# A change to a kernel

A Trainium2 kernel in raw Bass. Each change is traced through the code before it is run; then its result is given, and at the end why.

## The inputs

From the reference program:

~~~python
kernel_name = 'mk_seq_postln_d1_jaxref_r4_b46bf4'
~~~

The reference program's inputs, by name, type and shape:

~~~text
L0_attn_x: float32 [2, 2048, 256]
L0_attn_w_qkv: float32 [768, 256]
L0_attn_w_o: float32 [256, 256]
L0_attn_ln1_g: float32 [256]
L0_attn_ln1_b: float32 [256]
L0_attn_ln2_g: float32 [256]
L0_attn_ln2_b: float32 [256]
L0_attn_mlp_w1: float32 [1024, 256]
L0_attn_mlp_b1: float32 [1024]
L0_attn_mlp_w2: float32 [256, 1024]
L0_attn_mlp_b2: float32 [256]
L0_ffn_wqkv: float32 [2, 256, 1536]
L0_ffn_q_scale: float32 [2, 64]
L0_ffn_k_scale: float32 [2, 64]
L0_ffn_wo: float32 [2, 512, 256]
L0_ffn_ln_g: float32 [2, 256]
L0_ffn_ln_b: float32 [2, 256]
L0_ffn_w1: float32 [2, 256, 1364]
L0_ffn_b1: float32 [2, 1364]
L0_ffn_w2: float32 [2, 682, 256]
L0_ffn_b2: float32 [2, 256]
~~~

## The kernel

This version passes the check below. Parts that the changes do not touch are left out, as marked.

~~~python
from contextlib import ExitStack
import concourse.bass as bass
import numpy as np
from concourse import mybir
F32 = mybir.dt.float32
F32R = mybir.dt.float32r
I32 = mybir.dt.int32
ALU = mybir.AluOpType
ACT = mybir.ActivationFunctionType
AX = mybir.AxisListType
P = 128
B, SEQ, D = 2, 2048, 256
TOK = B * SEQ
NCH = TOK // P
U = 4
ITERS = NCH // U
KD = D // P
# ... lines 18 to 26 left out
class Attention:
    def __init__(self, heads, dim, rows, row_step):
# ... lines 29 to 37 left out
        self.WCOLS = KD * self.QKV + self.KO * D
# ... lines 39 to 43 left out
class Mlp:
    def __init__(self, hidden, gated, turns, z_banks, first_z_banks, early):
# ... lines 46 to 55 left out
        self.WCOLS = KD * self.IN + self.NF * D
MLP_A = Mlp(4 * D, False, (0, 4, 5, 6, 7, 3), (1, 2), (0, 1), 4)
MLP_B = Mlp(int(D * 4 * 2 / 3), True, (0, 2, 6, 7, 1, 3), (4, 5), (0, 2), 2)
WA = max(ATT_A.WCOLS, ATT_B.WCOLS)
WM = max(MLP_A.WCOLS, MLP_B.WCOLS)
A_FIRST, A_LAST = -4, NCH + 2
def a_chunk(n):
    return 0 <= n < NCH
# ... lines 64 to 66 left out
    before, now = (n - 1) % 3, n % 3
# ... lines 68 to 84 left out
def build(nc, io):
# ... lines 86 to 90 left out
    with ctx:
# ... lines 92 to 95 left out
        psum = ctx.enter_context(nc.psum_tensor("psum", [P, 8, 512], F32))
        bank = [psum[:, i, :] for i in range(8)]
        work = bank[0:3]
        scores = bank[3:5]
        probs_t = bank[5:7]
        heads_out = bank[7]
# ... lines 102 to 121 left out
        g_h32 = sbuf("g_h32", [P, KD, GT])
        g_h_hi, g_h_lo = sbuf("g_h_hi", [P, KD, GT], F32R), sbuf("g_h_lo", [P, KD, GT], F32R)
# ... lines 124 to 176 left out
        wm_raw = sbuf("wm_raw", [P, MLP_A.WCOLS], at=a_ctx)
# ... lines 178 to 201 left out
        SA = sems("a", """load0 load1 load2 load3 res0 res1 store0 store1 params phase_set
            ln_step ln_rstd z_ready xt_ready h32_ready h_hi h_lo
            projected v_copied qk_twice stack_t kt_hi kt_lo qt_rounded qt_ready
            scores_ready max_ready exp_ready pt_ready pt_copied select_ready pv_done head_copied
            out_steps o_ready o_hi o_lo y_ready""")
        SB = sems("b", """load0 load1 load2 load3 res0 res1 store0 store1 params
# ... lines 208 to 210 left out
            inv_ready inv_wide inv_spread r_copied o_scaled o_hi o_lo wo_ready y_ready""")
        mlp_names = """load0 load1 old0 old1 store out_store params stats aggr var rstd z_ready xt_ready h32_ready h_hi h_lo h_lo_pool
            in_ready gate_ready hid_ready u_hi u_lo_dve u_lo_pool y_ready y_added res_ready
            f_sum f_stats f_var f_rstd fin_ready"""
        MA = sems("ma", " ".join(n for n in mlp_names.split() if n not in ("hid_ready", "u_lo_pool", "out_store")))
        MB = sems("mb", mlp_names)
        def mlp_behind(layer):
            return (MLP_A, MA) if layer == 0 else (MLP_B, MB)
# ... lines 219 to 228 left out
        def sp_attention_a(sp):
# ... lines 230 to 235 left out
            def store(n):
                sp.wait_ge(S["y_ready"], n + 1)
# ... lines 238 to 253 left out
            for s in range(A_FIRST, A_LAST):
# ... lines 255 to 261 left out
                if s == 2 * U + 8:
                    for i in range(2):
                        sp.wait_ge(S[f"store{i}"], 16 + 16 * U)
                    sp_mlp(sp, MLP_A, MA, None, opening=True)
            for i in range(2):
                sp.wait_ge(S[f"store{i}"], 16 + 16 * (NCH // 2))
        def sp_attention(sp, layer, opening=False):
# ... lines 269 to 278 left out
            def store(n):
                sp.wait_ge(S["y_ready"], g0 + n + 1)
# ... lines 281 to 316 left out
        def sp_mlp(sp, c, S, layer, opening=False):
            def token_rows(ap, start, cols=slice(0, D), n=GT):
                return ap[start:start + n, cols].rearrange("(c p) d -> p c d", p=P)
            def load_old(t_local, slot):
                sp.dma_start(g_old[slot][:], token_rows(io["x"] if c is MLP_A else x_state, t_local * GT)).then_inc(
                    S[f"old{slot}"], 16)
            def load(t_local, slot):
                s = S[f"load{slot}"]
                halves = [g_in[slot][:, :, i, :] for i in range(3)]
                if c is MLP_A:
# ... lines 327 to 337 left out
            def store(t_local, t):
                sp.wait_ge(S["fin_ready"], t + 1)
                if c is MLP_A:
# ... lines 341 to 345 left out
            if opening == "last":
# ... lines 347 to 351 left out
                at = SEQ if c is MLP_A else (layer + 1) * (TOK + P) + SEQ
                sp.dma_start(x_state_sh[at:at + 1, :], zero_row[0:1, 1, :]).then_inc(zero_rows_stored, 16)
                return
            if opening:
# ... lines 356 to 359 left out
                if c is MLP_A:
# ... lines 361 to 390 left out
                sp.wait_ge(S["store"], base * n + n * NGRP)
                return
            else:
                for half in range(2):
                    sp.wait_ge(S["fin_ready"], base + NGRP + half)
                    sp.dma_start(token_rows(io["out"], (NGRP - 1) * GT + half * 2 * P, n=2 * P),
                                 g_fin[:, 2 * half:2 * half + 2, :]).then_inc(S["out_store"], 16)
            sp.wait_ge(S["out_store"], base * 16 + 16 * NGRP + 32)
        @block.sync
        def _(sp):
            for e in range(2):
                sp.sem_inc(SA[f"store{e}"], 16)
                sp.sem_inc(SB[f"store{e}"], 32)
            sp.sem_inc(MA["store"], 32)
            sp.sem_inc(MB["store"], 32)
            sp.sem_inc(MB["out_store"], 16)
            sp_attention_a(sp)
            sp.wait_ge(first_zero_stored, 16 * (LAYERS + 2))
            sp_mlp(sp, MLP_A, MA, None)
            for layer in range(LAYERS):
                sp_attention(sp, layer)
# ... lines 412 to 418 stand in the diff
            return nc.tensor.matmul(out, a_lo, b_hi, start=False, stop=last)
        def pe_attention_a(pe):
            c, S = ATT_A, SA
            W0, W1, W2, O = bank[0], bank[1], bank[2], bank[3]
            wqkv_hi = wa_hi[:, 0:KD * c.QKV].rearrange("p (k n) -> p k n", k=KD)
            wqkv_lo = wa_lo[:, 0:KD * c.QKV].rearrange("p (k n) -> p k n", k=KD)
            wo_hi = wa_hi[:, KD * c.QKV:c.WCOLS].rearrange("p (k n) -> p k n", k=c.KO)
            wo_lo = wa_lo[:, KD * c.QKV:c.WCOLS].rearrange("p (k n) -> p k n", k=c.KO)
            def transpose_z(m):
                pe.wait_ge(S["z_ready"], m + 1)
                if m > 0:
                    pe.wait_ge(S["h32_ready"], m)
                if a_chunk(m - 2):
                    pe.wait_ge(S["qt_ready"], m - 1)
                if a_chunk(m - 4):
                    pe.wait_ge(S["o_ready"], 2 * (m - 4) + 2)
                for k in range(KD):
                    mm = nc.tensor.transpose(W1[:, k * P:k * P + P], z[:, k * P:k * P + P], ident[:])
                mm.then_inc(S["xt_ready"], 1)
            def project(out, c0, w):
                for k in range(KD):
                    mm = product3(out[:, 0:w], h_hi[:, k * P:k * P + P], h_lo[:, k * P:k * P + P],
                                  wqkv_hi[:, k, c0:c0 + w], wqkv_lo[:, k, c0:c0 + w], k == 0, k == KD - 1)
                return mm
            def project_qk(n):
# ... lines 444 to 447 left out
                if n > 0:
                    pe.wait_ge(S["kt_lo"], n)
                project(W0, 0, 512).then_inc(S["projected"], 1)
            def project_v(n):
                pe.wait_ge(S["h32_ready"], min(n + 2, NCH))
                if n > 0:
                    pe.wait_ge(S["qt_ready"], n)
                if n > 2:
                    pe.wait_ge(S["o_lo"], n - 2)
# ... lines 457 to 468 left out
            def scores(n, p):
                if p == 0:
                    pe.wait_ge(S["kt_lo"], n + 1)
                    pe.wait_ge(S["qt_ready"], n + 1)
# ... lines 473 to 475 left out
                for j in range(2):
                    t = 2 * p + j
                    for part in range(2):
                        for g in range(4):
                            rows = slice(32 * g, 32 * g + 32)
                            out = bank[4 + g][:, j * 256:j * 256 + 256].rearrange("p (a k) -> p a k", a=2)
                            if a_batch_first(n):
                                mm = nc.tensor.matmul(out[:, now, :], q_t[rows, t, n % 2, :], k_t[part][rows, t, n % 3, :],
                                                      start=part == 0, stop=part == 1)
                            else:
                                mm = nc.tensor.matmul(out, q_t[rows, t, n % 2, :], k_t[part][rows, t, pair, :],
                                                      start=part == 0, stop=part == 1)
                mm.then_inc(S["scores_ready"], 2)
            def transpose_probs(i):
                pe.wait_ge(S["exp_ready"], i + 1)
                if i > 0:
                    pe.wait_ge(S["pt_copied"], i)
                for k in range(4):
                    mm = nc.tensor.transpose(W2[:, k * P:k * P + P], a_probs[:, i % 2, k, :], ident[:])
                mm.then_inc(S["pt_ready"], 1)
            def values(n, p):
                if n + p > 0:
                    pe.wait_ge(S["head_copied"], 2 * n + p)
# ... lines 499 to 505 stand in the diff
                    t = 2 * p + j
                    for m, probs_of in blocks:
                        for g in range(4):
                            mm = nc.tensor.matmul(O[32 * g:32 * g + 32, t * P:t * P + P], v_aug[:, m % VRING, 4 * t + g, :],
                                                  probs_of[:, 2 * p + g // 2, 2 * (g % 2) + j, :],
                                                  start=(m == blocks[0][0]), stop=(m == n), tile_position=(0, 32 * g))
                mm.then_inc(S["pv_done"], 1)
            def transpose_heads(n):
                pe.wait_ge(S["head_copied"], 2 * n + 2)
# ... lines 515 to 538 stand in the diff
                                  wo_hi[:, k, :], wo_lo[:, k, :], k == 0, k == KD - 1)
                mm.then_inc(S["out_steps"], 1)
            for s in a_steps():
                if s == NCH:
                    break
                if a_chunk(s):
# ... lines 545 to 552 stand in the diff
                    project_qk(s + 1)
                if a_chunk(s):
                    transpose_probs(4 * s)
                if a_chunk(s - 1):
                    values(s - 1, 1)
                if a_chunk(s):
                    scores(s, 1)
                    transpose_probs(4 * s + 1)
                if a_chunk(s + 1):
# ... lines 562 to 590 stand in the diff
            c, S, g0 = ATT_B, SB, layer * NCH
            W0, W1, W2, O = bank[0], bank[2], bank[1], bank[3]
            mlp, behind = mlp_behind(layer)
            early = [bank[i] for i in mlp.Z]
            wqkv_hi = wa_hi[:, 0:KD * c.QKV].rearrange("p (k n) -> p k n", k=KD)
            wqkv_lo = wa_lo[:, 0:KD * c.QKV].rearrange("p (k n) -> p k n", k=KD)
            wo_hi = wa_hi[:, KD * c.QKV:c.WCOLS].rearrange("p (k n) -> p k n", k=c.KO)
            wo_lo = wa_lo[:, KD * c.QKV:c.WCOLS].rearrange("p (k n) -> p k n", k=c.KO)
            def transpose_x(n):
                pe.wait_ge(S[f"load{n % U}"], b_load_count(layer, n))
                if n == 2:
                    pe.wait_ge(S["v_copied"], g0 + 1)
                    if layer > 0:
                        pe.wait_ge(behind["y_added"], 4 * NGRP * layer - 1)
                if n == 3:
                    pe.wait_ge(S["h_lo"], g0 + 3)
                if n > 3:
                    pe.wait_ge(S["v_copied"], g0 + n - 1)
                    pe.wait_ge(S["r_copied"], g0 + n - 3)
                src = x_in[:, n % U, :, :].rearrange("p a d -> p (a d)")
                out = early[0][:, n * D:n * D + D] if n < 2 else W2
                for k in range(KD):
                    mm = nc.tensor.transpose(out[:, k * P:k * P + P], src[:, k * P:k * P + P], ident[:])
                mm.then_inc(S["xt_ready"], 1)
            def project(n, part, out):
                for k in range(KD):
                    mm = product3(out[:], b_h_hi[:, n % 2, k * P:k * P + P], b_h_lo[:, n % 2, k * P:k * P + P],
                                  wqkv_hi[:, k, part * 512:part * 512 + 512], wqkv_lo[:, k, part * 512:part * 512 + 512],
                                  k == 0, k == KD - 1)
# ... lines 620 to 629 left out
            def project_k(n):
# ... lines 631 to 634 left out
                elif n == 1:
                    pe.wait_ge(S["k_squared"], g0 + 1)
                project(n, 1, W1 if n else early[1])
            def project_v(n):
                if n == 0:
                    pe.wait_ge(S["q_squared"], g0 + 1)
                elif n == 1:
# ... lines 642 to 654 left out
            def scores(n, r):
# ... lines 656 to 662 left out
                if n > 2 and r == 0:
                    pe.wait_ge(S["y_ready"], g0 + n - 2)
                pair, now = a_keys(n)
                at = n % 3 if b_batch_first(n) else pair
                for j in range(2):
                    t = 2 * r + j
                    outs = []
                    for b in range(2):
                        out = bank[4 + 2 * r + b][:, j * 256:j * 256 + 256].rearrange("p (a k) -> p a k", a=2)
# ... lines 672 to 678 left out
            def transpose_probs(n, r):
                i = 2 * (g0 + n) + r
                pe.wait_ge(S["exp_ready"], i + 1)
                if n == NCH - 1 and r == 1:
                    pe.wait_ge(S["y_ready"], g0 + NCH - 2)
                now = a_keys(n)[1]
                for k in range(4):
                    for half in (now,) if b_batch_first(n) else (0, 1):
                        at = (k % 2) * 256 + half * P
                        mm = nc.tensor.transpose(bank[4 + 2 * r + k // 2][:, at:at + P], b_probs[:, r, k, half, :], ident[:])
                mm.then_inc(S["pt_ready"], 1)
            def values(n, r):
                i = 2 * (g0 + n) + r
                pe.wait_ge(S["pt_act"], i + 1)
                pe.wait_ge(S["pt_dve"], i + 1)
                if r == 0:
                    pe.wait_ge(S["v_copied"], g0 + max(n + 1, 2))
                    if n > 0:
                        pe.wait_ge(S["o_scaled"], g0 + n)
                now = a_keys(n)[1]
                blocks = [(n, now)] if b_batch_first(n) else [(n - 1, 1 - now), (n, now)]
                for j in range(2):
                    t = 2 * r + j
                    for m, half in blocks:
                        for b in range(2):
                            rows, h = slice(64 * b, 64 * b + 64), 2 * t + b
                            mm = nc.tensor.matmul(O[rows, t * P:t * P + P], v_tok[m % U][:, h * 64:h * 64 + 64],
                                                  b_pt[:, r, 2 * j + b, half, :], start=(m == blocks[0][0]), stop=(m == n),
                                                  tile_position=(0, 64 * b))
                mm.then_inc(S["pv_done"], 1)
            def spread_inverse(n):
                pe.wait_ge(S["inv_wide"], g0 + n + 1)
                pe.wait_ge(S["v_copied"], g0 + min(n + 3, NCH))
                if n == NCH - 2:
                    pe.wait_ge(S["y_ready"], g0 + NCH - 3)
# ... lines 714 to 718 left out
            def out_project(n):
                if n == NCH - 4:
                    pe.wait_ge(S["r_copied"], g0 + NCH - 2)
                elif n == NCH - 3:
                    pe.wait_ge(S["max_ready"], 2 * (g0 + NCH))
                elif n == NCH - 1:
                    pe.wait_ge(S["pt_dve"], 2 * (g0 + NCH) - 1)
                else:
                    pe.wait_ge(S["pt_act"], 2 * (g0 + min(n + 2, NCH - 1)) + 1)
                pe.wait_ge(S["o_hi"], g0 + n + 1)
                pe.wait_ge(S["o_lo"], g0 + n + 1)
                for k in range(c.KO):
                    mm = product3(bank[b_out(n)][:, 0:D], b_o_hi[:, k * P:k * P + P], b_o_lo[:, k * P:k * P + P],
                                  wo_hi[:, k, :], wo_lo[:, k, :], k == 0, k == c.KO - 1)
                mm.then_inc(S["wo_ready"], 1)
# ... lines 734 to 745 left out
            for s in b_steps():
# ... lines 747 to 749 left out
                if b_chunk(s - 1):
                    values(s - 1, 0)
                    values(s - 1, 1)
                    spread_inverse(s - 1)
                if s == NCH + 1:
                    pe.wait_ge(S["pt_act"], 2 * (g0 + NCH))
                    pe.wait_ge(S["pt_dve"], 2 * (g0 + NCH))
                    pe_mlp(pe, MLP_B, MB, layer, opening=1)
                if s == NCH - 1:
                    out_project(s - 2)
# ... lines 760 to 769 left out
                if s == NCH - 2:
                    out_project(s - 2)
                if b_chunk(s):
                    transpose_probs(s, 1)
                if s == NCH - 1:
                    pe.wait_ge(S["kt_copied"], g0 + NCH)
                    pe.wait_ge(S["qt_copied"], g0 + NCH)
                    pe_mlp(pe, MLP_B, MB, layer, opening="z")
# ... lines 778 to 782 left out
                if b_chunk(s - 2) and s not in (NCH - 2, NCH - 1):
                    out_project(s - 2)
                if s == NCH:
                    pe_mlp(pe, MLP_B, MB, layer, opening=0)
                if b_chunk(s + 2):
                    project_v(s + 2)
            pe.wait_ge(S["y_ready"], g0 + NCH)
        def b_load_count(layer, n):
            return 48 * (layer * (NCH // U) + n // U + 1)
        def hidden_bank(c, f, part=0):
            return bank[c.TURNS[(2 * f + part if c.gated else f) % 6]]
        def z_bank(c, t, k):
            return bank[(c.FIRST_Z if t % NGRP == 0 else c.Z)[k]]
        B_LOWS = [("u_lo_dve", 1), ("u_lo_pool", 1), ("u_lo_dve", 2), ("u_lo_pool", 2), ("u_lo_pool", 3), ("u_lo_dve", 3)]
        def pe_mlp(pe, c, S, layer, opening=None):
            w1_hi = wm_hi[:, 0:KD * c.IN].rearrange("p (k n) -> p k n", k=KD)
            w1_lo = wm_lo[:, 0:KD * c.IN].rearrange("p (k n) -> p k n", k=KD)
            w2_hi = wm_hi[:, KD * c.IN:c.WCOLS].rearrange("p (k n) -> p k n", k=c.NF)
            w2_lo = wm_lo[:, KD * c.IN:c.WCOLS].rearrange("p (k n) -> p k n", k=c.NF)
            y_banks = [[bank[i] for i in c.Y[0:2]], [bank[i] for i in c.Y[2:4]]]
            def transpose_z(t, banks):
                pe.wait_ge(S["z_ready"], t + 1)
                for k in range(KD):
                    for i in range(4):
                        mm = nc.tensor.transpose(bank[banks[k]][:, i * P:i * P + P], g_z[:, i, k * P:k * P + P], ident[:])
                mm.then_inc(S["xt_ready"], 1)
            def hidden(t, f, steady):
# ... lines 810 to 813 left out
                elif per * f in (2, 4) and steady:
# ... lines 815 to 817 left out
                elif c.gated:
# ... lines 819 to 821 left out
                for out, c0, w in targets:
                    for k in range(KD):
                        mm = product3(out[0:w, :], w1_hi[:, k, c0:c0 + w], w1_lo[:, k, c0:c0 + w],
                                      g_h_hi[:, k, :], g_h_lo[:, k, :], k == 0, k == KD - 1)
                    mm.then_inc(S["in_ready"], 1)
            def down(t, half):
# ... lines 828 to 849 left out
                mm.then_inc(S["y_ready"], 1)
# ... lines 851 to 887 left out
        def _(pe):
            pe.wait_ge(consts_loaded, 32)
            pe_attention_a(pe)
            pe_mlp(pe, MLP_A, MA, None)
            for layer in range(LAYERS):
                pe_attention(pe, layer)
                pe_mlp(pe, MLP_B, MB, layer)
# ... lines 895 to 901 left out
        def dve_attention_a(v):
            c, S = ATT_A, SA
            W0, W1, W2 = bank[0], bank[1], bank[2]
# ... lines 905 to 922 left out
            def gain_bias(m):
# ... lines 924 to 930 left out
                for k in range(KD):
                    ins = nc.vector.tensor_scalar(h32[:, k * P:k * P + P], W1[:, k * P:k * P + P],
                                                  vec_a[:, k:k + 1], vec_a[:, 2 + k:3 + k], ALU.mult, ALU.add)
                ins.then_inc(S["h32_ready"], 1)
            def low_k_t(n):
                v.wait_ge(S["kt_hi"], n + 1)
                now = n % 3
                nc.vector.tensor_tensor(k_t[1][:, :, now, :], W0[:].rearrange("p (t q) -> p t q", q=P),
                                        k_t[0][:, :, now, :].bitcast(F32), ALU.subtract).then_inc(S["kt_lo"], 1)
            def finish_q_t(n):
# ... lines 941 to 945 left out
                nc.vector.scalar_tensor_tensor(q_t[:, :, n % 2, :], W1[:].rearrange("p (t q) -> p t q", q=P), row_kind[:, 0:1],
                                               q_rounded[:].bitcast(F32), ALU.mult, ALU.subtract).then_inc(S["qt_ready"], 1)
# ... lines 948 to 951 left out
                if i == 0:
                    v.wait_ge(S["params"], 32)
                    v.wait_ge(consts_set, 1)
                v.wait_ge(S["scores_ready"], i + 1)
                data = big[:].unsqueeze(2).to_broadcast([P, 4, P]) if a_batch_first(n) else s[:, :, 1 - now, :]
                nc.vector.copy_predicated(s[:, :, now, :], picks, data).then_inc(S["max_ready"], 1)
                v.wait_ge(S["max_ready"], 2 * i + 1)
                nc.vector.tensor_reduce(a_neg_max[:, n % 2, r, :], s[:, :, now, :], AX.X, ALU.min).then_inc(S["max_ready"], 1)
            def normalize_heads(n):
                v.wait_ge(S["out_steps"], 3 * n + 1)
                src = W1[:].rearrange("p (h d) -> p h d", d=32)
                nc.vector.reciprocal(a_inv[:], src[:, :, 16]).then_inc(S["o_ready"], 1)
                v.wait_ge(S["o_ready"], 2 * n + 1)
                nc.vector.tensor_tensor(heads(a_o), src[:, :, 0:16], a_inv[:].unsqueeze(2).to_broadcast([P, 16, 16]),
                                        ALU.mult).then_inc(S["o_ready"], 1)
            def split_o(n):
                v.wait_ge(S["o_hi"], n + 1)
                nc.vector.tensor_tensor(a_o_lo, W1[:, D:2 * D], a_o_hi.bitcast(F32), ALU.subtract).then_inc(S["o_lo"], 1)
            def add_residual(n):
                v.wait_ge(S["out_steps"], 3 * n + 3)
                v.wait_ge(S[f"res{n % 2}"], 16 * (n // 2 + 1))
                v.wait_ge(S[f"store{n % 2}"], 16 + 16 * (n // 2))
                nc.vector.tensor_tensor(y_out[:, n % 2, :], a_out(n)[:, 0:D], x_res[:, n % 2, :], ALU.add).then_inc(S["y_ready"], 1)
            for s in a_steps():
# ... lines 976 to 982 stand in the diff
                if a_chunk(s + 2):
                    gain_bias(s + 2)
# ... lines 985 to 992 stand in the diff
                    dve_mlp(v, MLP_A, MA, None, opening=1)
                if a_chunk(s + 4):
# ... lines 995 to 1010 stand in the diff
            def heads(ap):
                return ap.rearrange("p (h d) -> p h d", d=c.DH)
            def h_low(n):
                v.wait_ge(S["h_hi"], g0 + n + 1)
                nc.vector.tensor_tensor(b_h_lo[:, n % 2, :], W2[:, 0:D], b_h_hi[:, n % 2, :].bitcast(F32),
                                        ALU.subtract).then_inc(S["h_lo"], 1)
            def norms(n, i):
                v.wait_ge(S[["q_squared", "k_squared"][i]], g0 + n + 1)
                nc.vector.tensor_reduce(norm2[:, 8 * i:8 * i + 8], heads(squares[i][:, n % 2, :]), AX.X,
                                        ALU.add).then_inc(S["norm2_part"], 1)
                if i == 0:
                    v.wait_ge(S["norm2_part"], 2 * (g0 + n) + 2)
                    if g0 + n > 0:
                        v.wait_ge(S["rnorm_ready"], g0 + n)
                    nc.vector.tensor_scalar_max(norm2c[:], norm2[:], 1e-24).then_inc(S["norm2_ready"], 1)
            def rotate_q(n):
                v.wait_ge(S["rope_ready"], g0 + n + 1)
                rotate(nc.vector, 0, n, S["q_parts"])
                v.wait_ge(S["q_parts"], 4 * (g0 + n) + 3)
                nc.vector.tensor_tensor(cos_part[0][:], cos_part[0][:], squares[0][:, n % 2, :], ALU.add).then_inc(S["q_parts"], 1)
            def rotate_first_k():
# ... lines 1032 to 1053 left out
            def maxima(n, r):
# ... lines 1055 to 1062 left out
                for k in range(4):
                    out = masked[:, r, k, :, :].rearrange("p a q -> p (a q)")
                    src = bank[4 + 2 * r + k % 2][:, (k // 2) * 256:(k // 2) * 256 + 256]
# ... lines 1066 to 1079 left out
            def scale_o(n):
                v.wait_ge(S["r_copied"], g0 + n + 1)
                v.wait_ge(S["pv_done"], 2 * (g0 + n) + 2)
                if g0 + n > 0:
                    v.wait_ge(S["o_lo"], g0 + n)
                nc.vector.tensor_tensor(b_o[:], O[:], b_inv_t[:], ALU.mult).then_inc(S["o_scaled"], 1)
            def add_residual(n):
                v.wait_ge(S["wo_ready"], g0 + n + 1)
                v.wait_ge(S[f"res{n % 2}"], 16 * ((g0 + n) // 2 + 1))
                v.wait_ge(S[f"store{n % 2}"], 32 + 32 * ((g0 + n) // 2))
                nc.vector.tensor_tensor(y_out[:, n % 2, :], bank[b_out(n)][:, 0:D], x_res[:, n % 2, :], ALU.add).then_inc(S["y_ready"], 1)
            if opening == 1:
                v.wait_ge(S["h_hi"], g0 + 2)
                nc.vector.tensor_tensor(b_h_lo[:].rearrange("p n d -> p (n d)"), bank[mlp_behind(layer)[0].Z[0]][:],
# ... lines 1094 to 1106 left out
            if opening == 4:
                if layer == 0:
                    v.wait_ge(MA["f_sum"], NGRP)
# ... lines 1110 to 1112 left out
            for s in b_steps():
# ... lines 1114 to 1116 left out
                if s == NCH - 1:
                    dve_mlp(v, MLP_B, MB, layer, opening=0)
                    add_residual(s - 2)
                if b_chunk(s + 1) and s + 1 > 0:
                    rotate_q(s + 1)
                if s == 0:
                    scale_rotated(s + 1)
                    h_low(s + 3)
                    dve_mlp(v, *mlp_behind(layer), None if layer == 0 else layer - 1, opening="finish")
                if b_chunk(s - 1):
                    scale_o(s - 1)
                if s == NCH - 1:
                    dve_mlp(v, MLP_B, MB, layer, opening=1)
# ... lines 1130 to 1134 left out
                if s == NCH - 2:
                    add_residual(s - 2)
# ... lines 1137 to 1144 left out
                if s == NCH - 1:
                    dve_mlp(v, MLP_B, MB, layer, opening=2)
                    dve_mlp(v, MLP_B, MB, layer, opening=3)
# ... lines 1148 to 1152 left out
                if s == -1:
                    h_low(2)
                    dve_mlp(v, *mlp_behind(layer), None if layer == 0 else layer - 1, opening="finish_stats")
                if b_chunk(s - 2) and s not in (NCH - 2, NCH - 1):
                    add_residual(s - 2)
        def b_copy_probs(copy, n, r, pair):
            src = bank[4 + 2 * r + pair].rearrange("p (k a q) -> p k a q", k=2, a=2)
# ... lines 1160 to 1174 left out
        def m_load_count(c, t, slot):
            per = 16 if c is MLP_A else 48
            return (t - slot) * (per // 2) + per
        def dve_mlp(v, c, S, layer, opening=None):
            vec = vec_a if c is MLP_A else vec_b
            g0c = 4 if c is MLP_A else 0
# ... lines 1181 to 1199 left out
            def gain_bias(t):
                v.wait_ge(S["xt_ready"], t + 1)
                for k in range(KD):
                    nc.vector.tensor_scalar(g_h32[:, k, :], z_bank(c, t, k)[:], vec[:, g0c + k:g0c + k + 1],
                                            vec[:, g0c + 2 + k:g0c + 3 + k], ALU.mult, ALU.add).then_inc(S["h32_ready"], 1)
# ... lines 1205 to 1228 left out
            def add_product(t, slot, half):
# ... lines 1230 to 1233 left out
                v.wait_ge(S["y_ready"], t * 2 + (half + 1))
                for i in range(2 * half, 2 * half + 2):
                    y = bank[c.Y[i]]
# ... lines 1237 to 1254 left out
            def finish(t, slot, at=slice(0, 4), more=0):
                if at.start == 0:
                    if c is MLP_A:
# ... lines 1258 to 1331 left out
        def _(v):
# ... lines 1333 to 1336 left out
            dve_mlp(v, MLP_A, MA, None)
            for layer in range(LAYERS):
                dve_attention(v, layer)
                dve_mlp(v, MLP_B, MB, layer)
# ... lines 1341 to 1344 left out
        def act_attention_a(a):
            c, S = ATT_A, SA
            W0, W1, W2, O = bank[0], bank[1], bank[2], bank[3]
            def h_high(m):
                a.wait_ge(S["h32_ready"], m + 1)
# ... lines 1350 to 1373 left out
            def round_q_t(n):
# ... lines 1375 to 1377 left out
                else:
                    a.wait_ge(S["qt_ready"], n)
                nc.scalar.activation(q_rounded[:].rearrange("p t q -> p (t q)"), W1[:], ACT.Copy,
                                     scale=row_kind[:, 1:2]).then_inc(S["qt_rounded"], 1)
            def exponentials(i):
# ... lines 1383 to 1386 left out
                now = a_keys(n)[1]
                for k in range(4):
                    b, j = k // 2, k % 2
                    at = j * 256 + now * P
                    ins = nc.scalar.activation(a_probs[:, i % 2, k, :], bank[4 + 2 * (i % 2) + b][:, at:at + P], ACT.Exp,
                                               bias=a_neg_max[:, n % 2, r, k:k + 1], scale=-1.0)
                ins.then_inc(S["exp_ready"], 1)
            def copy_probs(i):
                n, r = a_round(i)
                a.wait_ge(S["pt_ready"], i + 1)
                if n > 0:
                    a.wait_ge(S["pv_done"], 2 * (n - 1) + r // 2 + 1)
                nc.scalar.activation(p_now[:, r, :, :].rearrange("p h q -> p (h q)"), W2[:], ACT.Copy).then_inc(S["pt_copied"], 1)
            def copy_heads(n, p):
                a.wait_ge(S["pv_done"], 2 * n + p + 1)
                if n > 0:
                    a.wait_ge(S["out_steps"], 3 * n - 2)
                at = slice(p * D, p * D + D)
                nc.scalar.activation(head_t[:, at], O[:, at], ACT.Copy).then_inc(S["head_copied"], 1)
            def o_high(n):
                a.wait_ge(S["out_steps"], 3 * n + 2)
                a.wait_ge(S["xt_ready"], min(n + 5, NCH))
                nc.scalar.activation(a_o_hi, W1[:, D:2 * D], ACT.Copy).then_inc(S["o_hi"], 1)
            for s in a_steps():
# ... lines 1411 to 1417 stand in the diff
                if a_chunk(s + 1):
                    copy_twice(s + 1, 1)
                if a_chunk(s):
                    exponentials(4 * s + 1)
# ... lines 1422 to 1427 stand in the diff
                    copy_probs(4 * s + 1)
                if a_chunk(s + 1):
                    copy_v(s + 1)
                if a_chunk(s):
                    exponentials(4 * s + 2)
# ... lines 1433 to 1438 stand in the diff
                if a_chunk(s + 2):
                    h_high(s + 2)
                if s + 2 == 0:
                    for k in range(SPLIT):
# ... lines 1443 to 1450 stand in the diff
            early = [bank[i] for i in mlp_behind(layer)[0].Z]
            def h_high(n):
                a.wait_ge(S["xt_ready"], g0 + n + 1)
                a.wait_ge(S["projected"], 3 * g0 + b_projected(n - 2, 2))
                nc.scalar.activation(b_h_hi[:, n % 2, :], W2[:, 0:D], ACT.Copy).then_inc(S["h_hi"], 1)
            def copy_qk(n, i):
                parts, squared = (("q_parts", "q_squared"), ("k_parts", "k_squared"))[i]
                a.wait_ge(S["projected"], 3 * g0 + b_projected(n, i))
                if g0 + n >= 2:
                    a.wait_ge(S[parts], 4 * (g0 + n - 1))
                src = (W0, W1)[i] if n else early[i]
                nc.scalar.activation(qk[i][:, n % 2, :], src[:], ACT.Copy)
                nc.scalar.activation(squares[i][:, n % 2, :], src[:], ACT.Square).then_inc(S[squared], 1)
            def copy_v(n):
                a.wait_ge(S["projected"], 3 * g0 + b_projected(n, 2))
                if n >= U:
                    a.wait_ge(S["pv_done"], 2 * (g0 + n - U + 1) + 2)
                nc.scalar.activation(v_tok[n % U][:], (early[0], bank[3], W2)[min(n, 2)][:], ACT.Copy).then_inc(S["v_copied"], 1)
            def k_t_high(n):
                a.wait_ge(S["qk_t"], 2 * (g0 + n) + 1)
                if n >= 3:
# ... lines 1472 to 1502 left out
            def o_high(n):
                a.wait_ge(S["o_scaled"], g0 + n + 1)
                if g0 + n > 0:
                    a.wait_ge(S["wo_ready"], g0 + n)
                nc.scalar.activation(b_o_hi[:], b_o[:], ACT.Copy).then_inc(S["o_hi"], 1)
# ... lines 1508 to 1511 left out
            if opening == 2:
                if layer == 0:
                    a.wait_ge(MA["fin_ready"], NGRP - 1)
# ... lines 1515 to 1522 left out
            for s in b_steps():
# ... lines 1524 to 1547 left out
                if b_chunk(s - 1):
                    o_high(s - 1)
                if s == NCH - 1:
                    act_mlp(a, MLP_B, MB, layer, opening=True)
# ... lines 1552 to 1555 left out
        def act_mlp(a, c, S, layer, opening=False):
            vec, b0 = (vec_a, 8) if c is MLP_A else (vec_b, 10)
            def h_high(t):
                a.wait_ge(S["h32_ready"], t * KD + KD)
                nc.scalar.activation(g_h_hi[:], g_h32[:], ACT.Copy).then_inc(S["h_hi"], 1)
            def gates(t, f):
                r = c.rows[f]
                if c.gated:
                    a.wait_ge(S["in_ready"], t * (2 * c.NF - 1) + 2 * f + 1)
                    if f >= RING:
                        a.wait_ge(S["hid_ready"], t * c.NF + (f - RING + 1))
                else:
                    a.wait_ge(S["in_ready"], t * c.NF + (f + 1))
                    if f >= RING:
                        a.wait_ge(S["u_lo_dve"], t * c.NF + (f - RING + 1))
                rows = slice(0, P) if r == P else slice(64, 64 + r)
                nc.scalar.activation(gate[f % RING][0:r, :], hidden_bank(c, f)[rows, :], ACT.Gelu,
                                     bias=vec[rows, b0 + f:b0 + f + 1]).then_inc(S["gate_ready"], 1)
            def high(t, f):
                r = c.rows[f]
                src = hid if c.gated else gate
                a.wait_ge(S["hid_ready"] if c.gated else S["gate_ready"], t * c.NF + (f + 1))
                nc.scalar.activation(u_hi[0:r, f, :], src[f % RING][0:r, :], ACT.Copy).then_inc(S["u_hi"], 1)
            def group(t, more, pieces):
                overlap = not more and next_layer(layer) < LAYERS
                if overlap:
                    act_attention(a, next_layer(layer), opening=1)
                gates(t, 0)
                for f in range(c.NF):
                    if f + 1 < c.NF:
                        gates(t, f + 1)
                    high(t, f)
                    if f < len(pieces):
                        split_high(a, w_raw, wa_hi, wa_loaded, wa_hi_done, ATT_B.WCOLS, pieces[f], 1 if layer is None else layer + 2)
                if more:
                    h_high(t + 1)
                if overlap:
                    act_attention(a, next_layer(layer), opening=2)
            base = 0 if layer is None else layer * NGRP
            if opening:
                h_high(base)
                return
            for t in range(NGRP):
                group(base + t, t + 1 < NGRP, wa_pieces(layer, t))
        @block.scalar
        def _(a):
            act_attention_a(a)
            act_mlp(a, MLP_A, MA, None)
            for layer in range(LAYERS):
                act_attention(a, layer)
                act_mlp(a, MLP_B, MB, layer)
        def pool_attention_a(pool):
            S = SA
            def inverse_std(m):
                pool.wait_ge(S["ln_step"], 3 * m + 3)
                if m > 0:
                    pool.wait_ge(S["z_ready"], m)
                nc.gpsimd.tensor_tensor(rstd[:], var_eps[:], minus_half[:, 0:1], ALU.pow).then_inc(S["ln_rstd"], 1)
            def h_low(m):
                pool.wait_ge(S["h_hi"], m + 1)
                nc.gpsimd.tensor_tensor(h_lo, h32[:], h_hi.bitcast(F32), ALU.subtract).then_inc(S["h_lo"], 1)
            def select(i):
                r = i % 4
                pool.wait_ge(S["pt_copied"], i + 1)
                now, before = p_now[:, r, :, :], p_before[:, r, :, :]
                if not a_batch_first(i // 4):
                    nc.gpsimd.affine_select(before, now, [[0, 4], [-1, P]], ALU.is_ge, 0.0, base=-1, channel_multiplier=1)
                nc.gpsimd.affine_select(now, now, [[0, 4], [1, P]], ALU.is_ge, 0.0, base=0, channel_multiplier=-1).then_inc(
                    S["select_ready"], 1)
            nc.gpsimd.memset(v_aug[:].rearrange("p n h d -> p (n h d)"), 1.0).then_inc(S["phase_set"], 1)
            pool.wait_ge(consts_set, 1)
            for s in a_steps():
                if a_chunk(s + 1):
                    h_low(s + 1)
                if a_chunk(s - 1):
                    select(4 * s - 2)
# ... lines 1632 to 1641 stand in the diff
                if s == NCH - 3:
                    pool_mlp(pool, MLP_A, MA, None, opening=0)
            pool.wait_ge(S["y_ready"], NCH)
        def pool_attention(pool, layer, opening=False):
            S, g0 = SB, layer * NCH
            def tables(n):
                pool.wait_ge(S[f"load{n % U}"], b_load_count(layer, n))
                if n == 0:
                    pool.wait_ge(S["params"], 64 + 16 * layer)
                if g0 + n > 0:
                    pool.wait_ge(S["q_parts"], 4 * (g0 + n))
                    pool.wait_ge(S["k_parts"], 4 * (g0 + n))
                nc.gpsimd.tensor_tensor(rope[:].rearrange("p a d -> p (a d)"), rope_in[:, n % U, :],
                                        rope_scale[:].rearrange("p a d -> p (a d)"), ALU.mult).then_inc(S["rope_ready"], 1)
            def rotate_k(n):
                if g0 + n > 0:
                    pool.wait_ge(S["k_rot"], g0 + n)
                pool.wait_ge(S["rope_ready"], g0 + n + 1)
                pool.wait_ge(S["norm2_part"], 2 * (g0 + n) + 1)
                rotate(nc.gpsimd, 1, n, S["k_parts"])
                pool.wait_ge(S["k_parts"], 4 * (g0 + n) + 3)
                nc.gpsimd.tensor_tensor(cos_part[1][:], cos_part[1][:], squares[1][:, n % 2, :], ALU.add).then_inc(S["k_parts"], 1)
# ... lines 1664 to 1668 left out
            def o_low(n):
                pool.wait_ge(S["o_hi"], g0 + n + 1)
                nc.gpsimd.tensor_tensor(b_o_lo[:], b_o[:], b_o_hi[:].bitcast(F32), ALU.subtract).then_inc(S["o_lo"], 1)
# ... lines 1672 to 1705 left out
            pool.wait_ge(S["y_ready"], g0 + NCH)
        def pool_mlp(pool, c, S, layer, opening=None):
# ... lines 1708 to 1714 left out
            def residual(t, slot, steady):
# ... lines 1716 to 1718 left out
                src = g_in[slot][:, :, 0:2, :] if c is MLP_A else g_in[slot][:, :, 0:3:2, :]
# ... lines 1720 to 1731 left out
            def group(t, slot, more, before, steady, pieces):
# ... lines 1733 to 1745 left out
                elif more:
# ... lines 1747 to 1770 left out
        def _(pool):
            pool_attention_a(pool)
            pool_mlp(pool, MLP_A, MA, None)
# ... lines 1774 to 1869 left out
~~~

## The check

Each version is built for the chip and then run in the instruction-level simulator with its race detector on. The run must end, and the outputs must be finite and agree with the reference within bounds. A version can fail by a data race, a semaphore race, a deadlock, NaN or inf, wrong values, a read of memory that it has not written, or a refusal by the build. The simulator fills memory that was never written with NaN and refuses most reads of bytes that still belong to an earlier tile.

## Change 1, to the kernel above

~~~diff
--- before.py
+++ after.py
@@ -412,7 +412,7 @@
                 sp_mlp(sp, MLP_B, MB, layer)
             sp.wait_ge(zero_rows_stored, 32 * LAYERS)
         def a_out(n):
-            return bank[3 if n < NCH - 2 else 2]
+            return bank[3 if n < NCH - 3 else 2]
         def product3(out, a_hi, a_lo, b_hi, b_lo, first, last):
             nc.tensor.matmul(out, a_hi, b_hi, start=first, stop=False)
             nc.tensor.matmul(out, a_hi, b_lo, start=False, stop=False)
@@ -499,7 +499,7 @@
                 if p == 0:
                     pe.wait_ge(S["v_copied"], n + 1)
                     if a_chunk(n - 2):
-                        pe.wait_ge(S["y_ready"], n - 1)
+                        pe.wait_ge(S["y_ready"], min(n - 1, NCH - 3))
                 pe.wait_ge(S["select_ready"], 4 * n + 2 * p + 2)
                 blocks = [(n, p_now)] if a_batch_first(n) else [(n - 1, p_before), (n, p_now)]
                 for j in range(2):
@@ -515,24 +515,24 @@
                 pe.wait_ge(S["qt_ready"], min(n + 3, NCH))
                 if n > 0:
                     pe.wait_ge(S["o_lo"], n)
-                if n == NCH - 2:
-                    pe.wait_ge(MA["h32_ready"], KD)
                 for r in range(4):
                     mm = nc.tensor.transpose(W1[:, r * P:r * P + P], head_t[:, r * P:r * P + P], ident[:])
                 mm.then_inc(S["out_steps"], 1)
             def transpose_o(n):
                 pe.wait_ge(S["o_ready"], 2 * n + 2)
+                if n == NCH - 3:
+                    pe.wait_ge(MA["h32_ready"], KD)
                 for k in range(KD):
                     mm = nc.tensor.transpose(W1[:, D + k * P:D + k * P + P], a_o[:, k * P:k * P + P], ident[:])
                 mm.then_inc(S["out_steps"], 1)
             def out_project(n):
                 pe.wait_ge(S["o_hi"], n + 1)
                 pe.wait_ge(S["o_lo"], n + 1)
-                if n < NCH - 2:
+                if n < NCH - 3:
                     pe.wait_ge(S["head_copied"], 2 * n + 4)
                 else:
                     pe.wait_ge(S["pt_copied"], 4 * NCH)
-                if n == NCH - 1:
+                if n > NCH - 3:
                     pe.wait_ge(S["y_ready"], n)
                 for k in range(KD):
                     mm = product3(a_out(n)[:, 0:D], a_o_hi[:, k * P:k * P + P], a_o_lo[:, k * P:k * P + P],
@@ -545,8 +545,13 @@
                     scores(s, 0)
                 if a_chunk(s - 1):
                     transpose_probs(4 * s - 1)
-                if a_chunk(s - 2):
+                if a_chunk(s - 2) and s < NCH - 1:
                     transpose_o(s - 2)
+                if s == NCH - 1:
+                    pe.wait_ge(S["kt_lo"], NCH)
+                    pe.wait_ge(S["qt_ready"], NCH)
+                    pe.wait_ge(S["o_ready"], 2 * (NCH - 3) + 2)
+                    pe_mlp(pe, MLP_A, MA, None, opening="z")
                 if a_chunk(s + 2):
                     transpose_z(s + 2)
                 if a_chunk(s + 1):
@@ -562,29 +567,28 @@
                     project_v(s + 1)
                     transpose_k(s + 1)
                 if s == NCH - 1:
-                    pe.wait_ge(S["kt_lo"], NCH)
-                    pe.wait_ge(S["qt_ready"], NCH)
-                    pe.wait_ge(S["o_lo"], NCH - 2)
-                    pe_mlp(pe, MLP_A, MA, None, opening="z")
-                if a_chunk(s - 2):
+                    transpose_o(NCH - 3)
+                elif a_chunk(s - 2):
                     out_project(s - 2)
                 if a_chunk(s + 1):
                     transpose_q(s + 1)
                 if a_chunk(s):
                     transpose_probs(4 * s + 2)
                     values(s, 0)
+                if s == NCH - 1:
+                    pe_mlp(pe, MLP_A, MA, None, opening=0)
                 if a_chunk(s - 1):
                     transpose_heads(s - 1)
             transpose_probs(4 * NCH - 1)
+            pe_mlp(pe, MLP_A, MA, None, opening=1)
             transpose_o(NCH - 2)
-            pe_mlp(pe, MLP_A, MA, None, opening=0)
+            out_project(NCH - 3)
             values(NCH - 1, 1)
             out_project(NCH - 2)
-            pe_mlp(pe, MLP_A, MA, None, opening=1)
+            pe_mlp(pe, MLP_A, MA, None, opening=2)
             transpose_heads(NCH - 1)
-            pe_mlp(pe, MLP_A, MA, None, opening=2)
+            pe_mlp(pe, MLP_A, MA, None, opening=3)
             transpose_o(NCH - 1)
-            pe_mlp(pe, MLP_A, MA, None, opening=3)
             out_project(NCH - 1)
             pe.wait_ge(S["y_ready"], NCH)
         def pe_attention(pe, layer, opening=False):
@@ -976,7 +980,7 @@
                 if a_chunk(s - 2):
                     normalize_heads(s - 2)
                 if s == NCH:
-                    dve_mlp(v, MLP_A, MA, None, opening=3)
+                    add_residual(NCH - 3)
                 if a_chunk(s):
                     maxima(4 * s)
                     maxima(4 * s + 1)
@@ -985,8 +989,10 @@
                     if s + 2 == 0:
                         for k in range(SPLIT):
                             split_low(v, nc.vector, w_raw, wa_lo, wa_hi, wa_hi_done, wa_split, c.WCOLS, k, 0)
-                if a_chunk(s - 2):
+                if a_chunk(s - 2) and s != NCH - 1:
                     split_o(s - 2)
+                if s == NCH - 1:
+                    dve_mlp(v, MLP_A, MA, None, opening=2)
                 if a_chunk(s + 3):
                     normalize(s + 3)
                 if s == NCH - 2:
@@ -995,16 +1001,19 @@
                     layer_norm_stats(s + 4)
                 if a_chunk(s):
                     maxima(4 * s + 2)
+                if s == NCH - 1:
+                    dve_mlp(v, MLP_A, MA, None, opening=3)
+                if a_chunk(s):
                     maxima(4 * s + 3)
-                if a_chunk(s - 2):
+                if s == NCH - 1:
+                    split_o(NCH - 3)
+                elif a_chunk(s - 2):
                     add_residual(s - 2)
                 if a_chunk(s + 1):
                     low_k_t(s + 1)
                     finish_q_t(s + 1)
                 if s == NCH - 3:
                     dve_mlp(v, MLP_A, MA, None, opening=0)
-                if s == NCH - 1:
-                    dve_mlp(v, MLP_A, MA, None, opening=2)
         def dve_attention(v, layer, opening=False):
             c, S, g0 = ATT_B, SB, layer * NCH
             W0, W1, W2, O = bank[0], bank[2], bank[1], bank[3]
@@ -1411,7 +1420,7 @@
                 if a_chunk(s - 1):
                     copy_heads(s - 1, 0)
                     copy_probs(4 * s - 1)
-                if a_chunk(s - 2):
+                if a_chunk(s - 2) and s != NCH - 1:
                     o_high(s - 2)
                 if a_chunk(s):
                     exponentials(4 * s)
@@ -1422,6 +1431,8 @@
                     copy_probs(4 * s)
                 if a_chunk(s + 1):
                     copy_twice(s + 1, 0)
+                if s == NCH - 1:
+                    act_mlp(a, MLP_A, MA, None, opening=True)
                 if a_chunk(s - 1):
                     copy_heads(s - 1, 1)
                 if a_chunk(s):
@@ -1433,6 +1444,8 @@
                 if a_chunk(s + 1):
                     round_k_t(s + 1)
                     round_q_t(s + 1)
+                if s == NCH - 1:
+                    o_high(NCH - 3)
                 if a_chunk(s):
                     exponentials(4 * s + 3)
                     copy_probs(4 * s + 2)
@@ -1443,8 +1456,6 @@
                         split_high(a, w_raw, wa_hi, wa_loaded, wa_hi_done, c.WCOLS, k, 0)
                 if 4 <= s < 4 + SPLIT:
                     split_high(a, wm_raw, wm_hi, wm_loaded, wm_hi_done, MLP_A.WCOLS, s - 4, 0)
-                if s == NCH - 1:
-                    act_mlp(a, MLP_A, MA, None, opening=True)
         def act_attention(a, layer, opening=False):
             c, S, g0 = ATT_B, SB, layer * NCH
             W0, W1, W2 = bank[0], bank[2], bank[1]
@@ -1632,10 +1643,11 @@
                     select(4 * s - 1)
                 if 5 <= s < 5 + SPLIT:
                     split_low(pool, nc.gpsimd, wm_raw, wm_lo, wm_hi, wm_hi_done, wm_split, MLP_A.WCOLS, s - 5, 0)
-                if s == NCH:
+                if a_chunk(s):
+                    select(4 * s)
+                if s == NCH - 1:
                     pool_mlp(pool, MLP_A, MA, None, opening=1)
                 if a_chunk(s):
-                    select(4 * s)
                     select(4 * s + 1)
                 if a_chunk(s + 4):
                     inverse_std(s + 4)
~~~

### Trace

1. Hunks in order, with NCH = TOK // P = 4096 / 128 = 32 and KD = 2.
 - `a_out`: chunk 29 moves from bank 3 to bank 2.
 - `values`: the `y_ready` wait is capped at 29.
 - `transpose_heads` drops the `MA["h32_ready"]` wait; `transpose_o` takes it at n = 29. `out_project` waits on `pt_copied` 128 from n = 29, and on `y_ready` n for n > 29.
 - PE step 31: opening "z" moves to before `transpose_probs(124)`, `transpose_o(29)` moves to where `out_project(29)` was, and opening 0 comes before `transpose_heads(30)`.
 - PE tail: opening 1, `transpose_o(30)`, `out_project(29)`, `values(31, 1)`, `out_project(30)`, and so on.
 - DVE: `add_residual(29)` moves to step 32; openings 2 and 3 and `split_o(29)` are placed within step 31.
 - ACT: `o_high(29)` and the MLP opening move within step 31.
 - Pool: `select(124)` moves before opening 1, which now runs at step 31.

2. `a_out` and `values`. O is bank 3. `values(31, 0)` waits `y_ready` for `min(30, 29)` = 29, which is `add_residual(28)`, the last reader of an `a_out` in bank 3, since 28 < 29. Chunks 29, 30 and 31 use bank 2. Does bank 2 (W2) still hold probabilities when `out_project(29)` writes it? `out_project(29)` waits `pt_copied` 128, the count after `copy_probs(127)`, the last reader of W2. Closed by that wait.

3. Opening "z" on PE at step 31. It writes banks 0 and 1 (FIRST_Z of MLP_A). Before it PE waits `kt_lo` 32, `qt_ready` 32 and `o_ready` 60.
 - W0's last reader shown is `low_k_t(31)`, which raises `kt_lo` to 32.
 - W1 holds head transposes of chunk 29, read by `normalize_heads(29)`, whose second increment brings `o_ready` to 2*29+2 = 60.
 - W1's earlier transposed a_o, for chunk 28, was read by `split_o(28)`. DVE issues this in step 30, and `transpose_heads(29)` already waited `o_lo` 29.
 
 The banks are free.

4. `transpose_o(29)` writes W1 columns 256 to 511 over z in bank 1. It waits `MA["h32_ready"]` KD = 2, which `gain_bias(0)` reaches after reading both z banks. The contents of DVE opening 2 are left out. ACT's `h_high(0)` reads `g_h32`, not PSUM. The printed reader is ordered.

5. Does step 31 move forward on every engine?
 - DVE `maxima(124)` and `maxima(125)` need `scores_ready` 125 and 126, and `scores(31, 0)` brings the count to 126.
 - `maxima(126)` needs `scores(31, 1)`, which PE issues after `values(30, 1)`.
 - `split_o(29)` needs `o_hi` 30 from `o_high(29)`. ACT waits there for `out_steps` 3*29+2 = 89.

 To count 89: heads 0..29 give 30, transpose_o 0..28 give 29 and out_project 0..28 give 29, making 88; `transpose_o(29)` makes 89. So `o_high(29)` runs, then `split_o(29)`, and `o_lo` is 30. `transpose_heads(30)` waits exactly `o_lo` 30. These links show no cycle.

6. `values(31, 0)` needs `select_ready` 4*31+2 = 126. Pool runs `select(124)`, opening 1, `select(125)`, so 126 selects are done. Pool's opening 1 body is left out. On the printed lines this is reachable.

7. Every consumer reads `out_steps` as a position in a fixed sequence; among them:
 - `normalize_heads`: `v.wait_ge(S["out_steps"], 3 * n + 1)`
 - `o_high`: `a.wait_ge(S["out_steps"], 3 * n + 2)`
 - `add_residual`: `v.wait_ge(S["out_steps"], 3 * n + 3)`
 
 These counts assume PE's order is heads(n), transpose_o(n), out_project(n), heads(n+1). Does the new order keep it for 29 and 30?
 
 In the old code at step 31, `transpose_o(29)` gave 89, `out_project(29)` 90 and `transpose_heads(30)` 91. In the new code `transpose_o(29)` gives 89, then `transpose_heads(30)` gives 90. `out_project(29)` now stands in the tail, after `transpose_o(30)`. The sequence is broken.

8. Following the tail. After `transpose_heads(30)`, PE issues `transpose_probs(127)` and opening 1, then `transpose_o(30)`, whose first line is `pe.wait_ge(S["o_ready"], 2 * n + 2)`, so it needs `o_ready` 62.
 
 `o_ready` 61 and 62 come only from `normalize_heads(30)`, run by DVE at the start of step 32 under `if a_chunk(s - 2):`. Its first wait is `out_steps` 3*30+1 = 91. The count stands at 90. The next increments in PE order are `transpose_o(30)` (91) and `out_project(29)` (92), and both sit behind the blocked wait. PE waits for DVE and DVE for PE.

9. Can anything else raise `out_steps` to 91? Its increments are in `transpose_heads`, `transpose_o` and `out_project`, all PE. The MLP pieces carry their own set MA. The diff does not edit the consumers' counts. ACT is held too: `copy_heads(31, 0)` waits `out_steps` 3*31-2 = 91. PE is one in-order program for these waits, so `out_project(29)` cannot pass the blocked wait.

10. Would `add_residual(29)` read too early, since its wait for 90 is met by `transpose_heads(30)`? It would, but on DVE it follows `normalize_heads(30)` in step 32, which never starts. That fault stays behind the hang.

11. Remaining places. `out_project(30)` waits `y_ready` 30, from `add_residual(29)`, before rewriting bank 2, and `out_project(31)` waits 31. Both waits suit the shared bank but lie after the block. PE openings 0 and 1 write hidden banks whose waits are partly left out. TURNS begins 0, 4, and `transpose_probs(127)` waits `exp_ready` 128 before opening 1, which covers the last read of bank 4 by `exponentials(127)`. Nothing printed there fails earlier.

12. Weighing. The circular wait between PE at `transpose_o(30)` (`o_ready` 62) and DVE at `normalize_heads(30)` (`out_steps` 91, standing at 90) holds on every schedule. The too-early `add_residual(29)` is second and is never reached. A race in the unseen opening bodies remains possible but is not supported by a printed line. The forecast is a hang near the end of the first attention phase.

Verdict before the run: it deadlocks (chance of passing: 4 in 100).

### Result

The version deadlocked.

~~~text
DeadlockException: Deadlock detected!
simulate(): machine quiescent with 14 timeline(s) still parked — deadlock:
  Core 0: PE waits for DVE, DVE waits for PE.
  The program has branches, so an instruction said to be still to come may never run.
  Core 0: PE is stuck at I-5738 (Matmult, kernel.py:526): a_o_ready (Sem144) is 60 and must be >= 62. DVE I-17279 (Reciprocal, kernel.py:967) would add 1, but DVE is stuck at it; 3 more instructions would add to it.
  Core 0: DVE is stuck at I-17279 (Reciprocal, kernel.py:967): a_out_steps (Sem143) is 90 and must be >= 91. PE I-5739 (Matmult, kernel.py:526) would add 1, but comes 1 instruction after I-5738, where PE is stuck; 5 more instructions would add to it.
~~~

## Why change 1 failed

Another version passed the same check. Against the failing version:

~~~diff
--- before.py
+++ after.py
@@ -577,15 +577,16 @@
                     values(s, 0)
                 if s == NCH - 1:
                     pe_mlp(pe, MLP_A, MA, None, opening=0)
-                if a_chunk(s - 1):
+                elif a_chunk(s - 1):
                     transpose_heads(s - 1)
             transpose_probs(4 * NCH - 1)
             pe_mlp(pe, MLP_A, MA, None, opening=1)
+            out_project(NCH - 3)
+            transpose_heads(NCH - 2)
+            values(NCH - 1, 1)
             transpose_o(NCH - 2)
-            out_project(NCH - 3)
-            values(NCH - 1, 1)
+            pe_mlp(pe, MLP_A, MA, None, opening=2)
             out_project(NCH - 2)
-            pe_mlp(pe, MLP_A, MA, None, opening=2)
             transpose_heads(NCH - 1)
             pe_mlp(pe, MLP_A, MA, None, opening=3)
             transpose_o(NCH - 1)
@@ -977,10 +978,10 @@
                 v.wait_ge(S[f"store{n % 2}"], 16 + 16 * (n // 2))
                 nc.vector.tensor_tensor(y_out[:, n % 2, :], a_out(n)[:, 0:D], x_res[:, n % 2, :], ALU.add).then_inc(S["y_ready"], 1)
             for s in a_steps():
+                if s == NCH:
+                    add_residual(NCH - 3)
                 if a_chunk(s - 2):
                     normalize_heads(s - 2)
-                if s == NCH:
-                    add_residual(NCH - 3)
                 if a_chunk(s):
                     maxima(4 * s)
                     maxima(4 * s + 1)
@@ -1418,8 +1419,11 @@
                 nc.scalar.activation(a_o_hi, W1[:, D:2 * D], ACT.Copy).then_inc(S["o_hi"], 1)
             for s in a_steps():
                 if a_chunk(s - 1):
-                    copy_heads(s - 1, 0)
+                    if s < NCH:
+                        copy_heads(s - 1, 0)
                     copy_probs(4 * s - 1)
+                    if s == NCH:
+                        copy_heads(s - 1, 0)
                 if a_chunk(s - 2) and s != NCH - 1:
                     o_high(s - 2)
                 if a_chunk(s):
~~~

`out_steps` is one counter raised by three PE helpers, and its readers take it by position: `normalize_heads` waits `3 * n + 1`, `o_high` `3 * n + 2`, `add_residual` `3 * n + 3`, `copy_heads` `3 * n - 2`. That fixes the order heads(n), transpose_o(n), out_project(n).

The change moves `out_project(NCH - 3)` to the tail behind `transpose_o(NCH - 2)`, while `transpose_heads(30)` stays in step 31. Heads 0..29 (30), transpose_o 0..28 (29) and out_project 0..28 (29) make 88; `transpose_o(29)` makes 89 and `transpose_heads(30)` 90. PE then blocks in `transpose_o(30)` on `o_ready` >= 62. Only `normalize_heads(30)` adds 61 and 62, and its reciprocal waits for 91. The next increment is that blocked `transpose_o(30)` itself. The message prints 60 against 62 and 90 against 91.

The repair's `elif` skips `transpose_heads(30)` in step 31, and the tail runs `out_project(NCH - 3)`, then `transpose_heads(NCH - 2)`, before `transpose_o(NCH - 2)`: 90, 91, 92. Putting `add_residual(NCH - 3)` before `normalize_heads` follows that order. ACT now issues `copy_probs(127)` before `copy_heads(31, 0)`, since `out_project(29)` waits `pt_copied` 128 while that copy waits `out_steps` 91. This cures the cycle.

The waits are in the code, so a chip would very likely hang too (not run).

The trace in hindsight. Steps 7 and 8 decided it, and step 8 derived both printed pairs, 60/62 and 90/91. One detail of step 11 is false: `exponentials(127)` reads banks 6 and 7, because its bank is `4 + 2 * (i % 2) + b` and 127 is odd; the last read of bank 4 is by `exponentials(126)`, which the wait for `exp_ready` 128 covers as well. Recounted: 30 + 29 + 29 = 88, then 89 and 90; `copy_heads(31, 0)` waits 3*31-2 = 91. The result settles that steps 3 to 6 do not block earlier, including Pool's opening 1, whose body is left out. Steps 4, 6 and 11 lean on left-out opening bodies. The second fault of step 10, `add_residual(29)` released by the wrong increment, was never reached; the passing version lacks it, because there `out_project(29)` gives the 90.

To carry over. When a change reorders increments of one semaphore shared by several helpers, list the new issue order and recompute each positional wait on it, such as `3 * n + 1`, also for the engines that feed the moved steps.
